# Cross-attention and routed expert feed-forward with LoRA, Winograd-style block products

A Trainium2 kernel in raw Bass, and a series of changes to it. Each change is traced through the code, then its result is given.

After attention and the first expert, the kernel runs STEPS = 14 steps; a step applies one expert to two batches, and at k = SWAP = 7 the other pair of batches takes over, with its transposed activations reloaded from x_spill. Each step has four weight pieces j = 4k to 4k + 3, kept in three rotating slots `piece[j % 3]` of one hand-laid SBUF arena whose tensors share bytes over time. The sync queue loads a piece, the vector engine forms the sums s1 to s4, the scalar engine copies a rounded high part, and the vector engine subtracts to leave the low part. The tensor engine then forms seven block products per piece, which the scalar and vector engines combine into gates, mids and the weighted down projection. All engines are ordered by explicit counting semaphores such as piece_loaded, piece_summed, piece_hi_made, piece_ready and p_mm.

## The inputs

The reference program's inputs, by name, type and shape:

~~~text
x: float32 [4, 512, 512]
ctx_512: float32 [4, 512, 128]
L0_xattn_W_k: float32 [128, 128]
L0_xattn_b_k: float32 [128]
L0_xattn_ln_gamma: float32 [512]
L0_xattn_ln_beta: float32 [512]
L0_ffn_Wg: float32 [8, 512, 512]
L0_ffn_Wu: float32 [8, 512, 512]
L0_ffn_Wd: float32 [8, 512, 512]
L0_ffn_Ga: float32 [2, 512, 64]
L0_ffn_Gb: float32 [2, 64, 512]
L0_ffn_Ua: float32 [2, 512, 64]
L0_ffn_Ub: float32 [2, 64, 512]
L0_ffn_Da: float32 [2, 512, 64]
L0_ffn_Db: float32 [2, 64, 512]
L0_ffn_Wr: float32 [512, 8]
L0_ffn_temperature: float32 [1]
~~~

## The kernel

This version passes the check below. Parts that the changes do not touch are left out, as marked.

~~~python
import math
from contextlib import ExitStack
import concourse.bass as bass
from concourse import mybir
B, S, D = 4, 512, 512
C = 128
E, F, R = 8, 512, 64
P = 128
KT = D // P
FT = F // P
TT = S // P
NBLK = B
LORA_EXPERTS = 2
POSITIONS = E
PLAIN = E - LORA_EXPERTS
PAIRS = ((0, 1), (2, 3))
FIRST_HALF = -1
EARLIER = FT
UNIT_CREDIT = 2
BLOCK_CREDIT = 4
GOLDEN_CENTER = 1.0 / math.e
GOLDEN_LOWER = 0.5 - math.log(4.0 / 3.0)
Z_LOWER = math.log(GOLDEN_LOWER / (1.0 - GOLDEN_LOWER))
Z_UPPER = 2.0 ** -23
SCALE = 512.0 ** -0.5
LN_EPS = 1e-5
SIM_EPS = 1e-6
EPS_OF_VAR = SIM_EPS / SCALE ** 2
ROUTER_STEPS = 14
OUT_BANK = [0, 1]
SIM_BANK = [2, 3, 0, 1]
STEPS = 2 * (POSITIONS - 1)
SWAP = POSITIONS - 1
GATE, UP = 0, 1
BANK_B, BANK_C = 1, 2
COMBO = {1: 2, 2: 3, 3: 7, 4: 1, 5: 4, 6: 5, 7: 6}
C12, C11, C22, C21 = 0, 1, 2, 3
DOWN_ORDER = (0, 2, 1, 3)
LORA_JOBS = ((0, 2), (0, 0), (0, 1), (1, 2), (1, 0), (1, 1))
HALF = S // 2
FIRST, SECOND, WHOLE = slice(0, HALF), slice(HALF, S), slice(0, S)
def xattn_ffn_kernel(nc, x, xT, ctxT, wkT, bk, gamma, beta, wg, wu, wd, loraT, lora, wr, temperature, out):
    fp32 = mybir.dt.float32
    f32r = mybir.dt.float32r
    ALU = mybir.AluOpType
    ACT = mybir.ActivationFunctionType
    AX = mybir.AxisListType
    with ExitStack() as ctx:
        def sb(name, shape, dt=fp32):
            return ctx.enter_context(nc.sbuf_tensor(name, shape, dt))
        def sem(name):
            return ctx.enter_context(nc.semaphore(name))
        arena_at = nc.sbuf_base + (-nc.sbuf_base) % 32
        arena = sb("arena", [P, (32 + 64 + 72 + 16 + 16) * 256])
        KB = 1024
        def at(name, kb, shape, dt=fp32):
            return nc.alloc_sbuf_tensor_at(name, shape, dt, offset=arena_at + int(kb * KB))
# ... lines 58 to 65 left out
        mid_lo = at("mid_lo", 176, [P, FT, S], f32r)
        silu = at("silu", 184, [P, 2, S])
        mid = at("mid", 188, [P, 2, S])
        zt = at("zt", 192, [P, TT, S])
        lora_a, lora_b, lora_w = (at(name, kb, shape) for name, kb, shape in
                                  (("lora_a", 16, [P, S]), ("lora_b", 20, [P, S]), ("lora_w", 24, [P, 4, S])))
        lora_a_split, lora_b_hi, lora_b_lo = (at(name, kb, [P, S], f32r) for name, kb in
                                              (("lora_a_split", 18), ("lora_b_hi", 22), ("lora_b_lo", 20)))
        x_back = at("x_back", 16, [P, 4, 2 * S])
        tx_hi = at("tx_hi", 96, [P, 3, 2 * S], f32r)
        tx_lo = at("tx_lo", 108, [P, 3, 2 * S], f32r)
        tx_sum = at("tx_sum", 108, [P, 3, 2 * S])
        t3_sum = at("t3_sum", 64 + 8, [P, 2 * S])
        piece = [at(f"piece{i}", kb, [P, 8, 2 * P]) for i, kb in enumerate((48, 120, 56))]
        piece_lo = [at(f"piece_lo{i}", kb, [P, 8, 2 * P], f32r) for i, kb in enumerate((48, 120, 56))]
        piece_hi = [at(f"piece_hi{i}", kb, [P, 7, 2 * P], f32r) for i, kb in enumerate((80, 128, 88))]
        wd_raw = at("wd_raw", 160, [P, FT, D])
        wd_lo = at("wd_lo", 160, [P, FT, D], f32r)
        wd_hi = at("wd_hi", 136, [P, FT, D], f32r)
# ... lines 85 to 93 left out
        x_spill = nc.dram_tensor("x_spill", [2, 2, P, KT * S], fp32, kind="Internal").ap()
        x21_spill = nc.dram_tensor("x21_spill", [P, 2 * S], fp32, kind="Internal").ap()
        acc_spill = nc.dram_tensor("acc_spill", [P, 2 * TT * D], fp32, kind="Internal").ap()
        merged = nc.dram_tensor("merged", [LORA_EXPERTS, 3, 512, 512], fp32, kind="Internal").ap()
# ... lines 98 to 125 left out
        rw = sb("rw", [P, B * TT * E])
        def in_raw(first, n):
            return w_raw[:, :, :, :].rearrange("p m k c -> p (m k c)")[:, first * 512:(first + n) * 512]
        x_cols = in_raw(0, 4).rearrange("p (k i) -> p k i", k=4)
# ... lines 130 to 140 left out
        tiles = ctx.enter_context(nc.psum_tensor("tiles", [P, 4, 512], fp32))
        gate_up = ctx.enter_context(nc.psum_tensor("gate_up", [P, 4, 512], fp32))
# ... lines 143 to 206 left out
        x_back_loaded = sem("x_back_loaded")
        x_again = {product: sem(f"x_again{product}") for product in (1, 2, 3)}
        sums_made = sem("sums_made")
        t_made = sem("t_made")
        t_hi_made = sem("t_hi_made")
        x_ready = sem("x_ready")
        acc_stored = sem("acc_stored")
        acc_loaded = sem("acc_loaded")
        piece_loaded = [sem(f"piece_loaded{i}") for i in range(3)]
        piece_summed = [sem(f"piece_summed{i}") for i in range(3)]
        piece_hi_made = sem("piece_hi_made")
        piece_ready = [sem(f"piece_ready{i}") for i in range(3)]
        wd_loaded = sem("wd_loaded")
        wd_hi_made = sem("wd_hi_made")
        wd_ready = sem("wd_ready")
        p_mm = [None] + [sem(f"p{i}_mm") for i in range(1, 8)]
        s1_made = sem("s1_made")
        p5_made = sem("p5_made")
        u2_made = sem("u2_made")
        c_made = [sem(f"c_made{i}") for i in range(3)]
        gates_made = sem("gates_made")
# ... lines 228 to 233 left out
        def reach(eng, s, count):
            if not isinstance(count, int) or count > 0:
                eng.wait_ge(s, count)
        def tile_of(a, t):
            return xacc[:, bass.ds((a * TT + t) * D, D)]
        def plain(ap):
            return ap.bitcast(fp32)
        def logitsT_of(a):
            return logitsT_last if a == B - 1 else logitsT_early
        def first_raw(m):
            return first_raw_all[:, (1 + m) * KT * S:(2 + m) * KT * S].rearrange("p (k i) -> p k i", k=KT)
        def block_of(xT, a):
            return xT[:, a * KT * S:(a + 1) * KT * S].rearrange("p (k i) -> p k i", k=KT)
        def expert_of(k):
            s = 1 + k % SWAP
            return s + LORA_EXPERTS if s < PLAIN else s - PLAIN
        def weights_of(k, m):
            e = expert_of(k)
            return merged[e, m, :, :] if e < LORA_EXPERTS else (wg, wu, wd)[m][e, :, :]
# ... lines 253 to 259 left out
        def gate_bank(j):
            return gate_up[:, 3 * (j % 2), :]
        def rows_of(bank):
            return bank.rearrange("p (h c) -> p h c", h=2)
        block = ctx.enter_context(nc.Block())
        @block.sync
        def _(sp):
            def load_x(a):
                sp.dma_start(xacc[:, a * TT * D:(a + 1) * TT * D].rearrange("p (t c) -> p t c", t=TT),
                             x[a, :, :].rearrange("(t p) c -> p t c", p=P)).then_inc(x_loaded, 16)
            def load_piece(j):
                k, m, f = j // 4, j % 4 // 2, j % 2
                source = weights_of(k, m).rearrange("(k p) f -> p k f", p=P)
                for g, cols in ((0, f + 2), (1, f)):
                    sp.dma_start(piece[j % 3][:, 2 * g:2 * g + 2, :].rearrange("p g (k c) -> p (g k) c", k=2),
                                 source[:, :, cols * P:(cols + 1) * P]).then_inc(piece_loaded[j % 3], 16)
            def load_next_piece(j):
                if j < 4 * STEPS:
                    sp.wait_ge(p_mm[4], j - 2)
                    load_piece(j)
            def load_wd(k):
                sp.dma_start(wd_raw[:, :, :], weights_of(k, 2).rearrange("(k p) f -> p k f", p=P)).then_inc(wd_loaded, 16)
            def load_lora(job):
                e, m = LORA_JOBS[job]
# ... lines 284 to 287 left out
            def store_merged(job):
                e, m = LORA_JOBS[job]
                sp.wait_ge(lora_added, 2 * job + 2)
                sp.dma_start(merged[e, m, :, :].rearrange("(k p) f -> p k f", p=P), lora_w[:, :, :]).then_inc(merged_stored, 16)
            def store_out(i, count):
                sp.wait_ge(d_added, count)
                sp.dma_start(out[i // TT, (i % TT) * P:(i % TT + 1) * P, :], xacc[:, i * D:(i + 1) * D])\
                  .then_inc(stored, 16)
            def load_xT(a):
                sp.dma_start(x_cols, xT[a, :, :].rearrange("(k p) i -> p k i", p=P)).then_inc(xT_loaded, 16)
            def load_context(a):
                sp.dma_start(ctxT_sb, ctxT[a, :, :]).then_inc(ctx_loaded, 16)
# ... lines 300 to 321 left out
                sp.wait_ge(transposed, (a - 1) * TT)
                load_xT(a)
            def store_x(a):
                sp.wait_ge(xT_lo_ready, (a + 1) * TT)
                for part, xT_part in enumerate((xT_hi, xT_lo)):
                    sp.dma_start(x_spill[a - 2, part, :, :], plain(xT_part[:, a * KT * S:(a + 1) * KT * S])).then_inc(x_stored, 16)
            def quadrant(b, part, first):
                return x_spill[b, part, :, first * S:(first + 2) * S]
            def load_back(slot, source):
                sp.dma_start(x_back[:, slot, :], source).then_inc(x_back_loaded, 16)
            store_x(B - 2)
            sp.wait_ge(gu_mm, EARLIER + (B - 1) * FT)
            sp.wait_ge(x_stored, 32)
            load_piece(0)
            store_x(B - 1)
            sp.wait_ge(gu_mm, EARLIER + B * FT)
            load_piece(1)
            sp.wait_ge(x_stored, 64)
            load_piece(2)
            sp.wait_ge(acc_done, BLOCK_CREDIT + B * TT)
# ... lines 342 to 349 left out
            for k in range(1, STEPS):
# ... lines 351 to 368 left out
                if k == SWAP - 1:
                    sp.wait_ge(sums_made, 6)
                    load_back(1, quadrant(0, 0, 0))
                    load_back(3, quadrant(0, 1, 0))
                    sp.dma_start(x21_spill, x_back[:, 2, :]).then_inc(x21_stored, 16)
                load_next_piece(4 * k + 4)
                if k == SWAP - 1:
# ... lines 376 to 379 left out
                if k != SWAP:
                    sp.wait_ge(d_mm, 8 * k)
                    load_wd(k)
                if k == SWAP - 1:
                    sp.wait_ge(sums_made, 8)
                    load_back(2, x21_spill)
                load_next_piece(4 * k + 5)
                if k < len(LORA_JOBS):
                    store_merged(k)
            for i in range(2 * TT):
                store_out(2 * TT + i, 8 * (STEPS - 1) + i + 1)
            sp.wait_ge(stored, 16 * B * TT)
        @block.gpsimd
        def _(pool):
            nc.gpsimd.memset(ident[:, :], 0.0).then_inc(consts_made, 1)
            nc.gpsimd.memset(below[:, :, :], 1.0).then_inc(consts_made, 1)
            nc.gpsimd.memset(neg_half[:, :], -0.5).then_inc(consts_made, 1)
            nc.gpsimd.memset(fold[:, :], 0.0).then_inc(consts_made, 1)
            pool.wait_ge(consts_made, 4)
            nc.gpsimd.affine_select(out=ident[:, :], in_=ident[:, :], compare_op=ALU.not_equal, fill=1.0,
                                    base=0, pattern=[[-1, P]], channel_multiplier=1).then_inc(masks_made, 1)
            nc.gpsimd.affine_select(out=below[:, :, :], in_=below[:, :, :], compare_op=ALU.is_gt, fill=0.0,
                                    base=0, pattern=[[1, E], [-1, E]], channel_multiplier=0).then_inc(masks_made, 1)
            for i in range(2):
                nc.gpsimd.affine_select(out=fold[:, :], in_=fold[:, :], compare_op=ALU.not_equal, fill=1.0,
                                        base=-i * E, pattern=[[-1, E]], channel_multiplier=1).then_inc(masks_made, 1)
                pool.wait_ge(masks_made, i + 3)
            pool.sem_inc(lo_made, UNIT_CREDIT)
            def inverse_root(a, i):
                pool.wait_ge(var_ready[i], a + 2)
                nc.gpsimd.tensor_tensor(rstd[:, i, :], var[:, i, :], neg_half[:, :], ALU.pow)\
                  .then_inc(rstd_ready[i], 1)
            def half_inverse_root(h, i):
                cols = slice(2 * h, 2 * h + 2)
                pool.wait_ge(var_ready[i], h + 1)
                nc.gpsimd.tensor_tensor(rstd[:, i, cols], var[:, i, cols], neg_half[:, cols], ALU.pow)\
                  .then_inc(rstd_ready[i], 1)
            def low_part(n, f, tokens=WHOLE):
                pool.wait_ge(hi_made, n * FT + f + 1 + EARLIER)
                if tokens == WHOLE:
                    pool.wait_ge(down_mm, n * TT + BLOCK_CREDIT)
                nc.gpsimd.tensor_tensor(mid_lo[:, f, tokens], mid[:, f % 2, tokens], plain(mid_hi[:, f, tokens]),
                                        ALU.subtract).then_inc(lo_made, 1)
            def first_gate_up_low_parts(pieces):
                for f in pieces:
                    cols = slice(f * P, (f + 1) * P)
                    pool.wait_ge(w_hi_made, f + 1)
                    for m in range(2):
                        ins = nc.gpsimd.tensor_tensor(w_lo[:, m, :, cols], first_raw(m)[:, :, cols],
                                                      plain(w_hi[:, m, :, cols]), ALU.subtract)
                    ins.then_inc(w_gu_ready, 1)
            def first_down_low_part(k):
                pool.wait_ge(w_hi_made, 5)
                ins = nc.gpsimd.tensor_tensor(w_lo[:, 2, k, :], first_raw(2)[:, k, :], plain(w_hi[:, 2, k, :]), ALU.subtract)
                if k == FT - 1:
                    ins.then_inc(w_d_ready, 1)
            def load_again(b, first, product):
                pool.wait_ge(p_mm[product], 4 * SWAP)
                cols = slice((b * KT + first) * S, (b * KT + first + 2) * S)
                for part, xT_part in enumerate((xT_hi, xT_lo)):
                    pool.dma_start(xT_part[:, cols], x_spill[b, part, :, first * S:(first + 2) * S].bitcast(f32r)).then_inc(x_again[product], 16)
            half_inverse_root(0, 1)
            half_inverse_root(1, 1)
            first_gate_up_low_parts((0,))
            half_inverse_root(0, 2)
            first_gate_up_low_parts((1, 2, 3))
            for f in range(FT):
                low_part(FIRST_HALF, f, FIRST)
                if f == 0:
                    half_inverse_root(1, 2)
                first_down_low_part(f)
            def first_expert(n, tokens=WHOLE):
                low_part(n, 0, tokens)
                inverse_root(n + 1, 1)
                low_part(n, 1, tokens)
                low_part(n, 2, tokens)
                inverse_root(n + 1, 2)
                low_part(n, 3, tokens)
            first_expert(0, SECOND)
            for n in range(1, B - 1):
                first_expert(n)
            for f in range(FT):
                low_part(B - 1, f)
            pool.wait_ge(x_stored, 64)
            load_again(0, 0, 1)
            load_again(1, 2, 3)
            load_again(0, 2, 2)
        @block.scalar
        def _(act):
            act.dma_start(wkT_sb, wkT).then_inc(wk_loaded, 16)
            act.dma_start(bk_col[:, :], bk.rearrange("(d o) -> d o", o=1)).then_inc(bk_loaded, 16)
            act.wait_ge(consts_made, 4)
            nc.scalar.activation(half_less_center[:, :], neg_half[:, 0:1], ACT.Copy, scale=2 * GOLDEN_CENTER - 1)\
              .then_inc(center_made, 1)
            def split_gate_up(g, f, src):
                cols = slice(f * P, (f + 1) * P)
# ... lines 476 to 478 left out
            def split_down(src):
                nc.scalar.activation(w_hi[:, 2, :, :], src(2), ACT.Copy).then_inc(w_hi_made, 1)
            def raw(m):
                return w_raw[:, m, :, :]
# ... lines 483 to 502 left out
            def copy_kvT(a):
                act.wait_ge(kv_mm, 2 * a + 2)
                reach(act, sim_mm, a * TT)
                nc.scalar.activation(kvT, gate_up[:, 3, :], ACT.Identity, bias=bk_col[:, 0:1]).then_inc(kvT_ready, 1)
# ... lines 507 to 525 left out
            def x_high_part(a, t, bank):
                act.wait_ge(transposed, a * TT + t + 1)
                nc.scalar.activation(block_of(xT_hi, a)[:, :, t * P:(t + 1) * P],
                                     bank.rearrange("p (k i) -> p k i", k=KT), ACT.Copy).then_inc(xT_hi_ready, 1)
            def lora_high_parts(q):
                act.wait_ge(lora_loaded, 80 * q + 80)
                nc.scalar.activation(lora_a_split[:, :], lora_a[:, :], ACT.Copy).then_inc(lora_hi, 1)
                nc.scalar.activation(lora_b_hi[:, :], lora_b[:, :], ACT.Copy).then_inc(lora_hi, 1)
# ... lines 534 to 557 left out
            def first_expert(n, more, tokens=WHOLE):
                if more:
                    center_context(n + 2)
                unit(n, 0, tokens)
                router_functions(n)
                unit(n, 1, tokens)
                if tokens == WHOLE:
                    exps(n + 1, PAIRS[0])
                if more:
                    copy_kv(n + 2)
                    copy_kvT(n + 2)
                if tokens == SECOND:
                    exps(n + 1, PAIRS[0])
                exps(n + 1, PAIRS[1])
                if more:
                    copy_outT(n + 2, tiles)
                unit(n, 2, tokens)
                unit(n, 3, tokens)
                for t in range(TT):
                    x_high_part(n + 1, t, gate_up[:, t, :])
# ... lines 578 to 580 left out
            unit(B - 1, 0)
            unit(B - 1, 1)
            router_functions(B - 1)
            unit(B - 1, 2)
            def t_high_part(to, source, made):
                act.wait_ge(t_made, made)
                nc.scalar.activation(to, source, ACT.Copy).then_inc(t_hi_made, 1)
            def piece_high_part(j):
                if j < 4 * STEPS:
                    act.wait_ge(piece_summed[j % 3], 4 * (j // 3) + 4)
                    nc.scalar.activation(piece_hi[j % 3][:, :, :], piece[j % 3][:, 1:8, :], ACT.Copy)\
                       .then_inc(piece_hi_made, 1)
            def wd_high_part(k):
                act.wait_ge(wd_loaded, 16 * k + 16)
                nc.scalar.activation(wd_hi[:, :, :], wd_raw[:, :, :], ACT.Copy).then_inc(wd_hi_made, 1)
            def copy_p1(j):
                act.wait_ge(p_mm[1], j + 1)
                reach(act, c_made[C11], j)
                nc.scalar.activation(s1_sb[:, :], gate_bank(j), ACT.Copy).then_inc(s1_made, 1)
            def copy_p5(j):
                act.wait_ge(p_mm[5], j + 1)
                reach(act, c_made[C22], j)
                nc.scalar.activation(p5_sb[:, :], gate_up[:, BANK_B, :], ACT.Copy).then_inc(p5_made, 1)
            def copy_u2(j):
                act.wait_ge(p_mm[6], j + 1)
                reach(act, c_made[C12], j)
                nc.scalar.activation(u2_sb, rows_of(gate_bank(j)), ACT.Copy).then_inc(u2_made, 1)
            def gate_silu(k, m, c):
                j = 4 * k + m
                if c == C21:
                    act.wait_ge(p_mm[4], j + 1)
                    nc.scalar.activation(gates[m][:, c, :], gate_bank(j), ACT.Silu).then_inc(gates_made, 1)
                else:
                    act.wait_ge(c_made[c], j + 1)
                    nc.scalar.activation(gates[m][:, c, :], gates[m][:, c, :], ACT.Silu).then_inc(gates_made, 1)
            def mid_high_part(k, m, c):
                act.wait_ge(mids_made, 8 * k + 4 * m + c + 1)
                h, f = 1 if c in (C12, C22) else 0, m if c in (C12, C11) else m + 2
                nc.scalar.activation(mids_hi[h][:, f, :], mids[h][:, f, :], ACT.Copy).then_inc(mids_hi_made, 1)
# ... lines 620 to 626 left out
            piece_high_part(1)
            act.wait_ge(x_stored, 64)
            for k in range(STEPS):
                j = 4 * k
                lora = k < len(LORA_JOBS)
                if k == SWAP:
                    mid_high_part(k - 1, 1, C12)
                    mid_high_part(k - 1, 1, C11)
                    act.wait_ge(p_mm[5], j)
                    t_high_part(tx_hi[:, 1, :], x_back[:, 1, :], 5)
                    mid_high_part(k - 1, 1, C22)
                    act.wait_ge(p_mm[6], j)
                    t_high_part(tx_hi[:, 2, :], x_back[:, 3, :], 7)
                    mid_high_part(k - 1, 1, C21)
                    act.wait_ge(p_mm[7], j)
                    t_high_part(xT_hi[:, KT * S:KT * S + 2 * S], x_back[:, 0, :], 6)
                    act.wait_ge(p_mm[4], j)
                    t_high_part(tx_hi[:, 0, :], x_back[:, 2, :], 8)
                    piece_high_part(j + 1)
# ... lines 646 to 702 left out
        def _(dve):
            dve.sem_inc(mid_made, UNIT_CREDIT)
            dve.sem_inc(acc_done, BLOCK_CREDIT)
            def set_eps(i, half, eps):
                nc.vector.memset(var[:, i, 2 * half:2 * half + 2], eps).then_inc(eps_set[i], 1)
# ... lines 708 to 741 left out
            def context_sum(a):
                dve.wait_ge(ctx_loaded, 16 * a + 16)
                reach(dve, ctx_centered_made, a)
                nc.vector.tensor_reduce(neg_ctx_sum[:, :], ctxT_sb, AX.X, ALU.add, negate=True).then_inc(ctx_sum_made, 1)
# ... lines 746 to 766 left out
            def read_scores(ts):
                for t in ts:
                    nc.vector.scalar_tensor_tensor(zt[:, t, :], tiles[:, SIM_BANK[t], :], mv2[:, t, 0:1], gamma_sb[:, :],
                                                   ALU.subtract, ALU.mult).then_inc(sim_read, 1)
            def sim_norm(a, pair, rstd_count=None):
                dve.wait_ge(rstd_ready[1], a + 2 if rstd_count is None else rstd_count)
                for t in pair:
                    dve.wait_ge(sim_read, a * TT + t + 1)
                    nc.vector.scalar_tensor_tensor(zt[:, t, :], zt[:, t, :], rstd[:, 1, t:t + 1], beta_sb[:, :],
                                                   ALU.mult, ALU.add).then_inc(z_ready, 1)
            def row_maxima(a, pair):
                for t in pair:
# ... lines 779 to 781 left out
            def add_attention(a, ts=range(TT)):
                for t in ts:
# ... lines 784 to 786 left out
                    nc.vector.scalar_tensor_tensor(tile_of(a, t), zt[:, t, :], rsum[:, t:t + 1], tile_of(a, t),
                                                   ALU.mult, ALU.add).then_inc(x2_ready, 1)
            def ln2_stats(a):
                dve.wait_ge(x2_ready, a * TT + TT)
# ... lines 791 to 794 left out
            def read_logitsT(a, banks):
                dve.wait_ge(logitsT_mm, a + 1)
                nc.vector.tensor_scalar(logitsT_of(a), banks[0:2 * E, 2, :], inv_temp[0:2 * E, 0:1], None, ALU.mult)\
                  .then_inc(logitsT_read, 1)
# ... lines 799 to 808 left out
                def over_experts(v):
                    return v[:, :, None].broadcast_to([P, TT, E])
# ... lines 811 to 844 left out
            def accumulate(n, b, s):
                for t in range(TT):
                    dve.wait_ge(down_mm, n * TT + t + 1 + BLOCK_CREDIT)
                    nc.vector.scalar_tensor_tensor(tile_of(b, t), tiles[:, t, :],
                                                   rw[:, bass.ds((b * TT + t) * E + s, 1)], tile_of(b, t),
                                                   ALU.mult, ALU.add).then_inc(acc_done, 1)
            def split_gate_up(g, f, src):
                cols = slice(f * P, (f + 1) * P)
# ... lines 853 to 861 left out
            def raw(m):
                return w_raw[:, m, :, :]
            def lora_a_low_part(job):
                dve.wait_ge(lora_hi, 2 * job + 2)
                nc.vector.tensor_tensor(lora_a_split[R:2 * R, :], lora_a[R:2 * R, :], plain(lora_a_split[R:2 * R, :]),
                                        ALU.subtract).then_inc(lora_a_split_done, 1)
            def add_lora(job):
                dve.wait_ge(lora_mm, job + 1)
                for h in range(2):
                    part = lora_w[:, 2 * h:2 * h + 2, :]
                    nc.vector.tensor_tensor(part, part, tiles[:, 2 * h:2 * h + 2, :], ALU.add).then_inc(lora_added, 1)
            def piece_sums(j):
                if j >= 4 * STEPS:
                    return
                w = piece[j % 3]
                a21, a22, a11, a12, s1, s2, s3, s4 = (w[:, i, :] for i in range(8))
                dve.wait_ge(piece_loaded[j % 3], 32 * (j // 3 + 1))
                nc.vector.tensor_tensor(s1, a21, a22, ALU.add).then_inc(piece_summed[j % 3], 1)
                nc.vector.tensor_tensor(s3, a11, a21, ALU.subtract).then_inc(piece_summed[j % 3], 1)
                dve.wait_ge(piece_summed[j % 3], 4 * (j // 3) + 1)
                nc.vector.tensor_tensor(s2, s1, a11, ALU.subtract).then_inc(piece_summed[j % 3], 1)
                dve.wait_ge(piece_summed[j % 3], 4 * (j // 3) + 3)
                nc.vector.tensor_tensor(s4, a12, s2, ALU.subtract).then_inc(piece_summed[j % 3], 1)
            def piece_low_part(j):
                if j >= 4 * STEPS:
                    return
                dve.wait_ge(piece_hi_made, j + 1)
                for first, last in ((1, 5), (5, 8)):
                    ins = nc.vector.tensor_tensor(piece_lo[j % 3][:, first:last, :], piece[j % 3][:, first:last, :],
                                                  plain(piece_hi[j % 3][:, first - 1:last - 1, :]), ALU.subtract)
                ins.then_inc(piece_ready[j % 3], 1)
            def wd_low_part(k):
                dve.wait_ge(wd_hi_made, k + 1)
                for h in range(2):
                    part = slice(2 * h, 2 * h + 2)
                    ins = nc.vector.tensor_tensor(wd_lo[:, part, :], wd_raw[:, part, :], plain(wd_hi[:, part, :]),
                                                  ALU.subtract)
                ins.then_inc(wd_ready, 1)
            def c_target(k, which, m, c):
                if which == GATE:
# ... lines 902 to 904 left out
            def combine(k, which, m, c):
                j = 4 * k + 2 * which + m
                target = c_target(k, which, m, c)
                if c == C12:
                    dve.wait_ge(u2_made, j + 1)
                    dve.wait_ge(p_mm[3], j + 1)
                    ins = nc.vector.tensor_tensor(rows_of(target), u2_sb, rows_of(gate_up[:, BANK_B, :]), ALU.add)
                elif c == C11:
                    dve.wait_ge(s1_made, j + 1)
                    dve.wait_ge(p_mm[2], j + 1)
                    ins = nc.vector.tensor_tensor(target, s1_sb[:, :], gate_up[:, BANK_C, :], ALU.add)
                else:
                    dve.wait_ge(p5_made, j + 1)
                    dve.wait_ge(p_mm[7], j + 1)
                    ins = nc.vector.tensor_tensor(target, p5_sb[:, :], gate_bank(j), ALU.add)
                ins.then_inc(c_made[c], 1)
            def make_mid(k, m, c):
                j = 4 * k + 2 + m
                target = c_target(k, UP, m, c)
                dve.wait_ge(gates_made, 8 * k + 4 * m + c + 1)
                if c == C21:
                    dve.wait_ge(p_mm[4], j + 1)
                    nc.vector.tensor_tensor(target, gates[m][:, c, :], gate_bank(j), ALU.mult).then_inc(mids_made, 1)
                else:
                    dve.wait_ge(c_made[c], j + 1)
                    nc.vector.tensor_tensor(target, gates[m][:, c, :], target, ALU.mult).then_inc(mids_made, 1)
            def add_down(k, h):
                b, s = 2 * (k // SWAP) + h, 1 + k % SWAP
                for t in range(TT):
                    dve.wait_ge(d_mm, 8 * k + 4 * h + t + 1)
                    nc.vector.scalar_tensor_tensor(tile_of(b, t), tiles[:, t, :],
                                                   rw[:, (b * TT + t) * E + s:(b * TT + t) * E + s + 1], tile_of(b, t),
                                                   ALU.mult, ALU.add).then_inc(d_added, 1)
            def difference(to, left, right):
                nc.vector.tensor_tensor(to, left, right, ALU.subtract).then_inc(t_made, 1)
            def t_low_part(made, to, source, hi):
                dve.wait_ge(t_hi_made, made)
                nc.vector.tensor_tensor(to, source, plain(hi), ALU.subtract).then_inc(x_ready, 1)
            t3 = slice(KT * S, KT * S + 2 * S)
            def x_sum(to, a, first):
                cols = slice((a * KT + first) * S, (a * KT + first + 2) * S)
                nc.vector.tensor_tensor(tx_sum[:, to, :], plain(xT_hi[:, cols]), plain(xT_lo[:, cols]), ALU.add)\
                  .then_inc(sums_made, 1)
            def back_sum(to, other, loaded):
                dve.wait_ge(x_back_loaded, 16 * loaded)
                nc.vector.tensor_tensor(x_back[:, to, :], x_back[:, to, :], x_back[:, other, :], ALU.add).then_inc(sums_made, 1)
            def mid_low_part(k, m, c):
                dve.wait_ge(mids_hi_made, 8 * k + 4 * m + c + 1)
                h, f = 1 if c in (C12, C22) else 0, m if c in (C12, C11) else m + 2
                nc.vector.tensor_tensor(mids_lo[h][:, f, :], mids[h][:, f, :], plain(mids_hi[h][:, f, :]), ALU.subtract)\
                  .then_inc(mids_lo_made, 1)
            def lora_b_low_part(job):
                nc.vector.tensor_tensor(lora_b_lo[:, :], lora_b[:, :], plain(lora_b_hi[:, :]), ALU.subtract)\
                  .then_inc(lora_b_split_done, 1)
# ... lines 959 to 972 left out
            def scores_of(t):
                return tiles[:, SIM_BANK[t], :]
            def x_of(t):
                return tile_of(0, t)
# ... lines 977 to 1004 left out
            def first_expert(n, more, tokens=WHOLE):
                a = n + 1
                if more:
                    context_sum(a + 1)
                x_stats(a)
                unit(n, 0, tokens)
                read_logitsT(n, gate_up)
                sim_scores(a, logits_of=n)
                if tokens == SECOND:
                    unit(n, 1, tokens)
                sim_norm(a, PAIRS[0])
                row_maxima(a, PAIRS[0])
                if tokens == WHOLE:
                    unit(n, 1, tokens)
                sim_norm(a, PAIRS[1])
                row_maxima(a, PAIRS[1])
                add_attention(a)
                unit(n, 2, tokens)
                ln2_stats(a)
                unit(n, 3, tokens)
                dve.wait_ge(rstd_ready[2], a + 2)
                for t in range(TT):
                    normalise(a, t, more)
                dve.wait_ge(w_gu_ready, 4)
                dve.wait_ge(w_d_ready, 1)
                for t in range(TT):
                    x_low_part(a, t, gate_up[:, t, :])
                router(n)
                dve.wait_ge(rw_ready, n + 1)
                accumulate(n, n, 0)
# ... lines 1035 to 1069 left out
            for k in range(STEPS):
# ... lines 1071 to 1078 left out
                if k == SWAP:
                    dve.wait_ge(x_back_loaded, 16 * 9)
                    dve.wait_ge(t_made, 7)
                    difference(x_back[:, 2, :], x_back[:, 2, :], x_back[:, 3, :])
# ... lines 1083 to 1087 left out
                    t_low_part(7, xT_lo[:, t3], x_back[:, 0, :], xT_hi[:, t3])
                    piece_sums(j + 1)
                    t_low_part(8, tx_lo[:, 0, :], x_back[:, 2, :], tx_hi[:, 0, :])
                    piece_low_part(j + 1)
                    add_down(k - 1, 0)
                    add_down(k - 1, 1)
                elif k > 0:
                    mid_low_part(k - 1, 1, C22)
                    make_mid(k - 1, 1, C21)
                    piece_sums(j + 1)
                if k in (0, SWAP):
                    for c in (C12, C11, C22):
                        combine(k, GATE, 0, c)
                    piece_sums(j + 2)
                    piece_low_part(j + 2)
                    combine(k, GATE, 1, C12)
                    combine(k, GATE, 1, C11)
                    wd_low_part(k)
                    combine(k, GATE, 1, C22)
                    piece_sums(j + 3)
                    if lora:
                        lora_a_low_part(k)
                        lora_b_low_part(k)
                    combine(k, UP, 0, C12)
                    piece_low_part(j + 3)
                else:
                    combine(k, GATE, 0, C12)
                    mid_low_part(k - 1, 1, C21)
                    combine(k, GATE, 0, C11)
                    combine(k, GATE, 0, C22)
                    piece_low_part(j + 1)
                    piece_sums(j + 2)
                    piece_low_part(j + 2)
                    if k == SWAP - 1:
                        back_sum(0, 1, 4)
                        back_sum(2, 3, 4)
                    if k == SWAP + 1:
                        dve.wait_ge(acc_loaded, 16)
                    add_down(k - 1, 0)
                    piece_sums(j + 3)
                    combine(k, GATE, 1, C12)
                    combine(k, GATE, 1, C11)
                    piece_low_part(j + 3)
                    combine(k, GATE, 1, C22)
                    if k == SWAP - 1:
                        back_sum(1, 3, 6)
                        dve.wait_ge(sums_made, 7)
                        difference(x_back[:, 1, :], x_back[:, 0, :], x_back[:, 1, :])
                        back_sum(3, 2, 8)
                        dve.wait_ge(sums_made, 8)
                        difference(x_back[:, 0, :], x_back[:, 3, :], x_back[:, 0, :])
                        dve.wait_ge(t_made, 6)
                        difference(x_back[:, 3, :], x_back[:, 3, :], x_back[:, 1, :])
                    add_down(k - 1, 1)
                    if lora:
                        lora_a_low_part(k)
                        lora_b_low_part(k)
                    piece_sums(j + 4)
                    combine(k, UP, 0, C12)
                if k == 0:
                    dve.wait_ge(down_mm, BLOCK_CREDIT + B * TT)
                combine(k, UP, 0, C11)
                make_mid(k, 0, C12)
                combine(k, UP, 0, C22)
                make_mid(k, 0, C11)
                mid_low_part(k, 0, C12)
                make_mid(k, 0, C22)
                mid_low_part(k, 0, C11)
                if k in (0, SWAP):
                    if lora:
                        add_lora(k)
                    mid_low_part(k, 0, C22)
                    piece_sums(j + 4)
                    make_mid(k, 0, C21)
                    piece_low_part(j + 4)
                else:
                    piece_low_part(j + 4)
                    mid_low_part(k, 0, C22)
                    wd_low_part(k)
                    if lora:
                        add_lora(k)
                    make_mid(k, 0, C21)
                combine(k, UP, 1, C12)
                mid_low_part(k, 0, C21)
                combine(k, UP, 1, C11)
                make_mid(k, 1, C12)
            k = STEPS - 1
            combine(k, UP, 1, C22)
# ... lines 1176 to 1185 left out
        def _(pe):
            pe.sem_inc(down_mm, BLOCK_CREDIT)
            def three_passes(dst, w_h, w_l, x_h, x_l, first, last):
                nc.tensor.matmul(dst, w_h, x_h, start=first, stop=False)
                nc.tensor.matmul(dst, w_h, x_l, start=False, stop=False)
                return nc.tensor.matmul(dst, w_l, x_h, start=False, stop=last)
# ... lines 1192 to 1197 left out
            def project_kvT(a):
                nc.tensor.matmul(gate_up[:, 3, :], wkT_sb, ctxT_sb, start=True, stop=True).then_inc(kv_mm, 1)
# ... lines 1200 to 1215 left out
            def transpose_x2(a, t, bank):
                pe.wait_ge(xn_ready, a * TT + t + 1)
                transpose_tile(bank, xn[t])
# ... lines 1219 to 1261 left out
            def low_rank(job):
# ... lines 1263 to 1272 left out
                ins.then_inc(lora_mm, 1)
            def product(j, i, dst, first=False, last=False):
                hi, lo = piece_hi[j % 3], piece_lo[j % 3]
                for kt in range(2):
# ... lines 1277 to 1281 left out
                    ins = nc.tensor.matmul(dst, w_h, x_l, start=False, stop=last and kt == 1, skip_group_check=True)
                ins.then_inc(p_mm[i], 1)
            def fourth(j):
                pe.wait_ge(c_made[C22], j + 1)
                product(j, 4, gate_bank(j), last=True)
            def quad(j, pending):
                k = j // 4
                swap = k == SWAP and j % 4 == 0
                start = j == 0
                pe.wait_ge(piece_ready[j % 3], j // 3 + 1)
                if j >= 2:
                    before = j - 2
                    if before % 4 < 2:
                        pe.wait_ge(gates_made, 8 * (before // 4) + 4 * (before % 4) + 4)
                    else:
                        pe.wait_ge(mids_made, 8 * (before // 4) + 4 * (before % 4 - 2) + 4)
                if swap:
                    pe.wait_ge(x_again[1], 32)
                product(j, 1, gate_bank(j), first=True)
                reach(pe, c_made[C12], j)
# ... lines 1302 to 1315 left out
                if swap:
                    pe.wait_ge(x_again[3], 32)
                product(j, 3, gate_up[:, BANK_B, :], last=True)
                reach(pe, c_made[C11], j)
                if swap:
                    pe.wait_ge(x_again[2], 32)
                product(j, 2, gate_up[:, BANK_C, :], first=True, last=True)
                pe.wait_ge(u2_made, j + 1)
# ... lines 1324 to 1332 left out
            def down_half(k, h, pending):
                pe.wait_ge(wd_ready, k + 1)
                r = 2 * k + h
                if r == 0:
# ... lines 1337 to 1376 left out
            def first_expert(n, more, tokens=WHOLE):
                a = n + 1
                unit(n, n, 0, tokens, n * TT + TT)
                pe.wait_ge(wr_split_done, 1)
                pe.wait_ge(mid_made, n * FT + EARLIER + UNIT_CREDIT)
                route(n, gate_up)
                pe.wait_ge(acc_done, n * TT + BLOCK_CREDIT)
                scores(a, 0)
                scores(a, 1)
                logits(n, gate_up)
                scores(a, 2)
                scores(a, 3)
                pe.wait_ge(logits_read, n + 1)
                unit(n, n, 1, tokens)
                unit(n, n, 2, tokens)
                if more:
                    pe.wait_ge(mid_made, n * FT + 2 + EARLIER + UNIT_CREDIT)
                    pe.wait_ge(ctx_loaded, 16 * a + 32)
                    project_kv(a + 1)
                    project_kvT(a + 1)
                    pe.wait_ge(sim_read, a * TT + TT)
                    for h in range(2):
                        x_times_kv(a + 1, h, tiles)
                    pe.wait_ge(kvT_ready, a + 2)
                unit(n, n, 3, tokens)
                if more:
                    pe.wait_ge(outT_ready, 2 * a + 4)
                pe.wait_ge(w_d_ready, 1)
                pe.wait_ge(sim_read, a * TT + TT)
                down(n, 0)
                down(n, 1)
                pe.wait_ge(mid_made, a * FT + EARLIER + UNIT_CREDIT)
                for t in range(TT):
                    transpose_x2(a, t, gate_up[:, t, :])
                down(n, 2)
                down(n, 3)
# ... lines 1413 to 1446 left out
def kernel(**inputs):
# ... lines 1448 to 1451 left out
    def ffn(name):
        return _np.asarray(inputs["L0_ffn_" + name])
# ... lines 1454 to 1469 left out
    for name, value in given.items():
        a = _np.ascontiguousarray(value)
        arrays[f"in_{name}_dram"] = a
        args.append(nc.dram_tensor(f"in_{name}_dram", a.shape, _mybir.dt.from_np(a.dtype), kind="ExternalInput").ap())
    args.append(nc.dram_tensor("out_0_dram", (B, S, D), _mybir.dt.float32, kind="ExternalOutput").ap())
# ... lines 1475 to 1478 left out
~~~

## The check

Each version is built for the chip and then run in the instruction-level simulator with its race detector on. The run must end, and the outputs must be finite and agree with the reference within bounds. A version can fail by a data race (a PSUM bank conflict among them), a semaphore race, a deadlock, NaN or inf, wrong values, a read of memory that it has not written, or a refusal by the build. The simulator fills memory that was never written with NaN and refuses most reads of bytes that still belong to an earlier tile.

## Change 1, to the kernel above

~~~diff
--- before.py
+++ after.py
@@ -72,6 +72,8 @@
         lora_a_split, lora_b_hi, lora_b_lo = (at(name, kb, [P, S], f32r) for name, kb in
                                               (("lora_a_split", 18), ("lora_b_hi", 22), ("lora_b_lo", 20)))
         x_back = at("x_back", 16, [P, 4, 2 * S])
+        xT_hi_again = at("xT_hi_again", 32, [P, B * KT * S])
+        xT_lo_again = at("xT_lo_again", 64, [P, B * KT * S])
         tx_hi = at("tx_hi", 96, [P, 3, 2 * S], f32r)
         tx_lo = at("tx_lo", 108, [P, 3, 2 * S], f32r)
         tx_sum = at("tx_sum", 108, [P, 3, 2 * S])
@@ -213,9 +215,9 @@
         acc_stored = sem("acc_stored")
         acc_loaded = sem("acc_loaded")
         piece_loaded = [sem(f"piece_loaded{i}") for i in range(3)]
-        piece_summed = [sem(f"piece_summed{i}") for i in range(3)]
+        piece_summed = sem("piece_summed")
         piece_hi_made = sem("piece_hi_made")
-        piece_ready = [sem(f"piece_ready{i}") for i in range(3)]
+        piece_ready = sem("piece_ready")
         wd_loaded = sem("wd_loaded")
         wd_hi_made = sem("wd_hi_made")
         wd_ready = sem("wd_ready")
@@ -329,6 +331,11 @@
                 return x_spill[b, part, :, first * S:(first + 2) * S]
             def load_back(slot, source):
                 sp.dma_start(x_back[:, slot, :], source).then_inc(x_back_loaded, 16)
+            def load_again(b, first, product):
+                sp.wait_ge(p_mm[product], 4 * SWAP)
+                cols = slice((b * KT + first) * S, (b * KT + first + 2) * S)
+                for part, xT_part in enumerate((xT_hi_again, xT_lo_again)):
+                    sp.dma_start(xT_part[:, cols], quadrant(b, part, first)).then_inc(x_again[product], 16)
             store_x(B - 2)
             sp.wait_ge(gu_mm, EARLIER + (B - 1) * FT)
             sp.wait_ge(x_stored, 32)
@@ -386,6 +393,10 @@
                 load_next_piece(4 * k + 5)
                 if k < len(LORA_JOBS):
                     store_merged(k)
+                if k == SWAP - 1:
+                    load_again(0, 0, 1)
+                    load_again(1, 2, 3)
+                    load_again(0, 2, 2)
             for i in range(2 * TT):
                 store_out(2 * TT + i, 8 * (STEPS - 1) + i + 1)
             sp.wait_ge(stored, 16 * B * TT)
@@ -433,11 +444,6 @@
                 ins = nc.gpsimd.tensor_tensor(w_lo[:, 2, k, :], first_raw(2)[:, k, :], plain(w_hi[:, 2, k, :]), ALU.subtract)
                 if k == FT - 1:
                     ins.then_inc(w_d_ready, 1)
-            def load_again(b, first, product):
-                pool.wait_ge(p_mm[product], 4 * SWAP)
-                cols = slice((b * KT + first) * S, (b * KT + first + 2) * S)
-                for part, xT_part in enumerate((xT_hi, xT_lo)):
-                    pool.dma_start(xT_part[:, cols], x_spill[b, part, :, first * S:(first + 2) * S].bitcast(f32r)).then_inc(x_again[product], 16)
             half_inverse_root(0, 1)
             half_inverse_root(1, 1)
             first_gate_up_low_parts((0,))
@@ -460,10 +466,6 @@
                 first_expert(n)
             for f in range(FT):
                 low_part(B - 1, f)
-            pool.wait_ge(x_stored, 64)
-            load_again(0, 0, 1)
-            load_again(1, 2, 3)
-            load_again(0, 2, 2)
         @block.scalar
         def _(act):
             act.dma_start(wkT_sb, wkT).then_inc(wk_loaded, 16)
@@ -587,7 +589,7 @@
                 nc.scalar.activation(to, source, ACT.Copy).then_inc(t_hi_made, 1)
             def piece_high_part(j):
                 if j < 4 * STEPS:
-                    act.wait_ge(piece_summed[j % 3], 4 * (j // 3) + 4)
+                    act.wait_ge(piece_summed, 4 * j + 4)
                     nc.scalar.activation(piece_hi[j % 3][:, :, :], piece[j % 3][:, 1:8, :], ACT.Copy)\
                        .then_inc(piece_hi_made, 1)
             def wd_high_part(k):
@@ -876,12 +878,12 @@
                 w = piece[j % 3]
                 a21, a22, a11, a12, s1, s2, s3, s4 = (w[:, i, :] for i in range(8))
                 dve.wait_ge(piece_loaded[j % 3], 32 * (j // 3 + 1))
-                nc.vector.tensor_tensor(s1, a21, a22, ALU.add).then_inc(piece_summed[j % 3], 1)
-                nc.vector.tensor_tensor(s3, a11, a21, ALU.subtract).then_inc(piece_summed[j % 3], 1)
-                dve.wait_ge(piece_summed[j % 3], 4 * (j // 3) + 1)
-                nc.vector.tensor_tensor(s2, s1, a11, ALU.subtract).then_inc(piece_summed[j % 3], 1)
-                dve.wait_ge(piece_summed[j % 3], 4 * (j // 3) + 3)
-                nc.vector.tensor_tensor(s4, a12, s2, ALU.subtract).then_inc(piece_summed[j % 3], 1)
+                nc.vector.tensor_tensor(s1, a21, a22, ALU.add).then_inc(piece_summed, 1)
+                nc.vector.tensor_tensor(s3, a11, a21, ALU.subtract).then_inc(piece_summed, 1)
+                dve.wait_ge(piece_summed, 4 * j + 1)
+                nc.vector.tensor_tensor(s2, s1, a11, ALU.subtract).then_inc(piece_summed, 1)
+                dve.wait_ge(piece_summed, 4 * j + 3)
+                nc.vector.tensor_tensor(s4, a12, s2, ALU.subtract).then_inc(piece_summed, 1)
             def piece_low_part(j):
                 if j >= 4 * STEPS:
                     return
@@ -889,7 +891,7 @@
                 for first, last in ((1, 5), (5, 8)):
                     ins = nc.vector.tensor_tensor(piece_lo[j % 3][:, first:last, :], piece[j % 3][:, first:last, :],
                                                   plain(piece_hi[j % 3][:, first - 1:last - 1, :]), ALU.subtract)
-                ins.then_inc(piece_ready[j % 3], 1)
+                ins.then_inc(piece_ready, 1)
             def wd_low_part(k):
                 dve.wait_ge(wd_hi_made, k + 1)
                 for h in range(2):
@@ -1288,7 +1290,7 @@
                 k = j // 4
                 swap = k == SWAP and j % 4 == 0
                 start = j == 0
-                pe.wait_ge(piece_ready[j % 3], j // 3 + 1)
+                pe.wait_ge(piece_ready, j + 1)
                 if j >= 2:
                     before = j - 2
                     if before % 4 < 2:
~~~

The change reissues the x_spill reloads from the sync queue through new fp32 views xT_hi_again and xT_lo_again, and replaces the per-slot piece_summed and piece_ready semaphores with single counters. Two things are to be checked: whether the views write the bytes that the swap-step matmuls read, in a form valid as their f32r operands, and whether load_again's p_mm waits depend only on sync loads issued earlier.

Each view is a separate `at` allocation of B * KT * S = 8192 fp32, 32 KB, so they cover 32-64 KB and 64-96 KB. A block of xT_hi is 8 KB; `load_piece(0)`, at 48 KB, waits until block 2 is stored and `load_piece(2)`, at 56 KB, until block 3 is, which puts xT_hi itself at 32 KB.

At j = 28 `quad` waits on `x_again[1]`, then `product(j, 1, gate_bank(j), first=True)` reads the reloaded x. The diff leaves that operand on xT_hi and xT_lo, yet the first reload, columns 0 to 1024, is written as xT_hi_again. A matmul through xT_hi therefore reads bytes that belong to another tensor, and the simulator refuses it. `plain` only bitcasts one tensor; this is a second one. On a chip the bytes would hold the same bits, so only the simulator's rule is broken.

The `p_mm[product]` waits ask for 28, the products of pieces 0 to 27. At k = 6 `load_next_piece(4 * k + 4)` and `load_next_piece(4 * k + 5)`, pieces 28 and 29, stand ahead of them on sync. Those waits close no circle.

Verdict: it reads memory that it has not written, or goes out of bounds.

Result: the version read memory that it had not written, or went out of bounds.

~~~text
RuntimeError: Attempt to read data for sbuf tensor xT_hi_50 (id: 8) accessed memory that's potentially conflicting with
  - xT_hi_again_68 (line 57, 
~~~

## Change 2, to the kernel above

This one passes the check and is taken as given; some later changes start from it.

~~~diff
--- before.py
+++ after.py
@@ -438,6 +438,33 @@
                 cols = slice((b * KT + first) * S, (b * KT + first + 2) * S)
                 for part, xT_part in enumerate((xT_hi, xT_lo)):
                     pool.dma_start(xT_part[:, cols], x_spill[b, part, :, first * S:(first + 2) * S].bitcast(f32r)).then_inc(x_again[product], 16)
+            def piece_sums(j):
+                if j >= 4 * STEPS:
+                    return
+                w = piece[j % 3]
+                a21, a22, a11, a12, s1, s2, s3, s4 = (w[:, i, :] for i in range(8))
+                pool.wait_ge(piece_loaded[j % 3], 32 * (j // 3 + 1))
+                nc.gpsimd.tensor_tensor(s1, a21, a22, ALU.add).then_inc(piece_summed[j % 3], 1)
+                nc.gpsimd.tensor_tensor(s3, a11, a21, ALU.subtract).then_inc(piece_summed[j % 3], 1)
+                pool.wait_ge(piece_summed[j % 3], 4 * (j // 3) + 1)
+                nc.gpsimd.tensor_tensor(s2, s1, a11, ALU.subtract).then_inc(piece_summed[j % 3], 1)
+                pool.wait_ge(piece_summed[j % 3], 4 * (j // 3) + 3)
+                nc.gpsimd.tensor_tensor(s4, a12, s2, ALU.subtract).then_inc(piece_summed[j % 3], 1)
+            def piece_low_part(j):
+                if j >= 4 * STEPS:
+                    return
+                pool.wait_ge(piece_hi_made, j + 1)
+                for first, last in ((1, 5), (5, 8)):
+                    ins = nc.gpsimd.tensor_tensor(piece_lo[j % 3][:, first:last, :], piece[j % 3][:, first:last, :],
+                                                  plain(piece_hi[j % 3][:, first - 1:last - 1, :]), ALU.subtract)
+                ins.then_inc(piece_ready[j % 3], 1)
+            def wd_low_part(k):
+                pool.wait_ge(wd_hi_made, k + 1)
+                for h in range(2):
+                    part = slice(2 * h, 2 * h + 2)
+                    ins = nc.gpsimd.tensor_tensor(wd_lo[:, part, :], wd_raw[:, part, :], plain(wd_hi[:, part, :]),
+                                                  ALU.subtract)
+                ins.then_inc(wd_ready, 1)
             half_inverse_root(0, 1)
             half_inverse_root(1, 1)
             first_gate_up_low_parts((0,))
~~~

## Change 3, on top of change 2

~~~diff
--- before.py
+++ after.py
@@ -488,9 +488,25 @@
             for f in range(FT):
                 low_part(B - 1, f)
             pool.wait_ge(x_stored, 64)
-            load_again(0, 0, 1)
-            load_again(1, 2, 3)
-            load_again(0, 2, 2)
+            for k in range(STEPS):
+                j = 4 * k
+                if k == SWAP:
+                    load_again(0, 0, 1)
+                    load_again(1, 2, 3)
+                    load_again(0, 2, 2)
+                if k not in (0, SWAP):
+                    piece_sums(j + 1)
+                    piece_low_part(j + 1)
+                piece_sums(j + 2)
+                piece_low_part(j + 2)
+                if k in (0, SWAP):
+                    wd_low_part(k)
+                piece_sums(j + 3)
+                piece_low_part(j + 3)
+                piece_sums(j + 4)
+                piece_low_part(j + 4)
+                if k not in (0, SWAP):
+                    wd_low_part(k)
         @block.scalar
         def _(act):
             act.dma_start(wkT_sb, wkT).then_inc(wk_loaded, 16)
@@ -1121,7 +1137,6 @@
                 elif k > 0:
                     mid_low_part(k - 1, 1, C22)
                     make_mid(k - 1, 1, C21)
-                    piece_sums(j + 1)
                 if k in (0, SWAP):
                     for c in (C12, C11, C22):
                         combine(k, GATE, 0, c)
@@ -1136,25 +1151,19 @@
                         lora_a_low_part(k)
                         lora_b_low_part(k)
                     combine(k, UP, 0, C12)
-                    piece_low_part(j + 3)
                 else:
                     combine(k, GATE, 0, C12)
                     mid_low_part(k - 1, 1, C21)
                     combine(k, GATE, 0, C11)
                     combine(k, GATE, 0, C22)
-                    piece_low_part(j + 1)
-                    piece_sums(j + 2)
-                    piece_low_part(j + 2)
                     if k == SWAP - 1:
                         back_sum(0, 1, 4)
                         back_sum(2, 3, 4)
                     if k == SWAP + 1:
                         dve.wait_ge(acc_loaded, 16)
                     add_down(k - 1, 0)
-                    piece_sums(j + 3)
                     combine(k, GATE, 1, C12)
                     combine(k, GATE, 1, C11)
-                    piece_low_part(j + 3)
                     combine(k, GATE, 1, C22)
                     if k == SWAP - 1:
                         back_sum(1, 3, 6)
@@ -1169,7 +1178,6 @@
                     if lora:
                         lora_a_low_part(k)
                         lora_b_low_part(k)
-                    piece_sums(j + 4)
                     combine(k, UP, 0, C12)
                 if k == 0:
                     dve.wait_ge(down_mm, BLOCK_CREDIT + B * TT)
@@ -1184,13 +1192,9 @@
                     if lora:
                         add_lora(k)
                     mid_low_part(k, 0, C22)
-                    piece_sums(j + 4)
                     make_mid(k, 0, C21)
-                    piece_low_part(j + 4)
                 else:
-                    piece_low_part(j + 4)
                     mid_low_part(k, 0, C22)
-                    wd_low_part(k)
                     if lora:
                         add_lora(k)
                     make_mid(k, 0, C21)
~~~

The change adds a gpsimd loop over STEPS that runs piece_sums, piece_low_part, wd_low_part and, at SWAP, load_again, and deletes several of the vector engine's calls. Two things are to be checked: whether each piece and each wd_raw is processed by exactly one engine at k in (0, SWAP), and whether load_again's p_mm waits can be met by work queued ahead of them on gpsimd.

At k = 0 the gpsimd loop runs piece_sums(2), piece_low_part(2), wd_low_part(0) and piece_sums(3). The vector branch `if k in (0, SWAP):` still holds `piece_sums(j + 2)`, `piece_low_part(j + 2)`, `wd_low_part(k)` and `piece_sums(j + 3)`. Pieces 2 and 3, then 30 and 31, and both steps' wd_raw are handled twice.

Both copies of piece_sums(2) open on `piece_loaded[2]` >= 32, and no wait puts one behind the other. Gpsimd's `s2` subtraction reads s1, index 4 of piece[2]; the vector copy's first add writes that s1 with no wait on the read. That is a data race. A second fault is the count: two s1 and two s3 increments already make the 4 that piece_high_part(2) awaits, before s2 and s4 exist, and wd_ready gets 2 for one step. piece_sums(2) is the first doubled call on both engines, so its collision comes first.

`load_again` waits for 4 * SWAP = 28, the products of pieces 0 to 27. Steps 0 to 6 queue pieces 2, 3, 4 and so on up to 28 ahead of it on gpsimd, so that place holds.

Verdict: it fails with a data race.

Result: the version failed with a data race.

~~~text
RaceCondition: Single-core race (core 0)
WRITE(piece2_74) without proper synchronization with prior op READ(piece2_74) which is Pool instruction #58, but this WRITE is only synchronized with Pool instructions through #55.
Prior Instruction I-546 :  PL TensorTensor wait:S[piece_summed2]>=1 out=[dt.float32@piece2_74_set+1280:[[2048, 128], [1, 256]]] in=[dt.float32@piece2_74_set+1024:[[2048, 128], [1, 256]], dt.float32@piece2_74_set+512:[[2048, 128], [1, 256]]] op=AluOpType.subtract  update:S[piece_summed2]++1
Current Instruction I-3264 : DVE TensorTensor wait:S[piece_loaded2]>=32 out=[dt.float32@piece2_74_set+1024:[[2048, 128], [1, 256]]] in=[dt.float32@piece2_74_set:[[2048, 128], [1, 256]], dt.float32@piece2_74_set+256:[[2048, 128], [1, 256]]] op=AluOpType.add  update:S[piece_summed2]++1
~~~

## Change 4, on top of change 2

~~~diff
--- before.py
+++ after.py
@@ -488,9 +488,25 @@
             for f in range(FT):
                 low_part(B - 1, f)
             pool.wait_ge(x_stored, 64)
-            load_again(0, 0, 1)
-            load_again(1, 2, 3)
-            load_again(0, 2, 2)
+            for k in range(STEPS):
+                j = 4 * k
+                if k == SWAP:
+                    load_again(0, 0, 1)
+                    load_again(1, 2, 3)
+                    load_again(0, 2, 2)
+                if k not in (0, SWAP):
+                    piece_sums(j + 1)
+                    piece_low_part(j + 1)
+                piece_sums(j + 2)
+                piece_low_part(j + 2)
+                if k in (0, SWAP):
+                    wd_low_part(k)
+                piece_sums(j + 3)
+                piece_low_part(j + 3)
+                piece_sums(j + 4)
+                piece_low_part(j + 4)
+                if k not in (0, SWAP):
+                    wd_low_part(k)
         @block.scalar
         def _(act):
             act.dma_start(wkT_sb, wkT).then_inc(wk_loaded, 16)
@@ -1125,36 +1141,26 @@
                 if k in (0, SWAP):
                     for c in (C12, C11, C22):
                         combine(k, GATE, 0, c)
-                    piece_sums(j + 2)
-                    piece_low_part(j + 2)
                     combine(k, GATE, 1, C12)
                     combine(k, GATE, 1, C11)
-                    wd_low_part(k)
                     combine(k, GATE, 1, C22)
-                    piece_sums(j + 3)
                     if lora:
                         lora_a_low_part(k)
                         lora_b_low_part(k)
                     combine(k, UP, 0, C12)
-                    piece_low_part(j + 3)
                 else:
                     combine(k, GATE, 0, C12)
                     mid_low_part(k - 1, 1, C21)
                     combine(k, GATE, 0, C11)
                     combine(k, GATE, 0, C22)
-                    piece_low_part(j + 1)
-                    piece_sums(j + 2)
-                    piece_low_part(j + 2)
                     if k == SWAP - 1:
                         back_sum(0, 1, 4)
                         back_sum(2, 3, 4)
                     if k == SWAP + 1:
                         dve.wait_ge(acc_loaded, 16)
                     add_down(k - 1, 0)
-                    piece_sums(j + 3)
                     combine(k, GATE, 1, C12)
                     combine(k, GATE, 1, C11)
-                    piece_low_part(j + 3)
                     combine(k, GATE, 1, C22)
                     if k == SWAP - 1:
                         back_sum(1, 3, 6)
@@ -1169,7 +1175,6 @@
                     if lora:
                         lora_a_low_part(k)
                         lora_b_low_part(k)
-                    piece_sums(j + 4)
                     combine(k, UP, 0, C12)
                 if k == 0:
                     dve.wait_ge(down_mm, BLOCK_CREDIT + B * TT)
@@ -1184,13 +1189,9 @@
                     if lora:
                         add_lora(k)
                     mid_low_part(k, 0, C22)
-                    piece_sums(j + 4)
                     make_mid(k, 0, C21)
-                    piece_low_part(j + 4)
                 else:
-                    piece_low_part(j + 4)
                     mid_low_part(k, 0, C22)
-                    wd_low_part(k)
                     if lora:
                         add_lora(k)
                     make_mid(k, 0, C21)
~~~

The change adds a gpsimd loop over STEPS that runs piece_sums, piece_low_part, wd_low_part and, at SWAP, load_again, and deletes several of the vector engine's calls. Two things are to be checked: whether load_again's p_mm waits can be met by work queued ahead of them on gpsimd, and whether piece_sums(j + 1) runs on exactly one engine at every k.

At k = 7 `load_again` waits for p_mm[1], p_mm[3] and p_mm[2] to reach 4 * SWAP = 28, the products of pieces 0 to 27. Ahead of it on gpsimd, k = 0 prepares pieces 2, 3 and 4, and k = 1 to 6 prepare 4k + 1 to 4k + 4, ending at piece 28. No piece those products need stands behind the wait, so this place holds.

The vector branch `elif k > 0:` keeps `piece_sums(j + 1)`, while the loop calls it under `if k not in (0, SWAP):`. At k = 1 both engines sum piece 5, in slot 2, and each copy opens on `piece_loaded[2]` >= 64. Gpsimd's s2 reads s1, index 4 of piece[2]; the vector copy's first add writes s1. The vector call just ahead, `make_mid(k - 1, 1, C21)`, waits for step 0's gates and product 4 of piece 3, neither of which follows gpsimd's sums of piece 5. The write is unordered against the read: a data race.

The count breaks too: from 4, two s1 and two s3 increments give the 8 that piece_high_part(5) awaits, with s2 and s4 unwritten. That fault needs these same unordered copies, so the race is met first.

Verdict: it fails with a data race.

Result: the version failed with a data race.

~~~text
RaceCondition: Single-core race (core 0)
WRITE(piece2_74) without proper synchronization with prior op READ(piece2_74) which is Pool instruction #78, but this WRITE is only synchronized with Pool instructions through #75.
Prior Instruction I-579 :  PL TensorTensor wait:S[piece_summed2]>=5 out=[dt.float32@piece2_74_set+1280:[[2048, 128], [1, 256]]] in=[dt.float32@piece2_74_set+1024:[[2048, 128], [1, 256]], dt.float32@piece2_74_set+512:[[2048, 128], [1, 256]]] op=AluOpType.subtract  update:S[piece_summed2]++1
Current Instruction I-3336 : DVE TensorTensor wait:S[piece_loaded2]>=64 out=[dt.float32@piece2_74_set+1024:[[2048, 128], [1, 256]]] in=[dt.float32@piece2_74_set:[[2048, 128], [1, 256]], dt.float32@piece2_74_set+256:[[2048, 128], [1, 256]]] op=AluOpType.add  update:S[piece_summed2]++1
~~~

## Change 5, to the kernel above

~~~diff
--- before.py
+++ after.py
@@ -72,6 +72,8 @@
         lora_a_split, lora_b_hi, lora_b_lo = (at(name, kb, [P, S], f32r) for name, kb in
                                               (("lora_a_split", 18), ("lora_b_hi", 22), ("lora_b_lo", 20)))
         x_back = at("x_back", 16, [P, 4, 2 * S])
+        xT_hi_again = at("xT_hi_again", 32, [P, B * KT * S])
+        xT_lo_again = at("xT_lo_again", 64, [P, B * KT * S])
         tx_hi = at("tx_hi", 96, [P, 3, 2 * S], f32r)
         tx_lo = at("tx_lo", 108, [P, 3, 2 * S], f32r)
         tx_sum = at("tx_sum", 108, [P, 3, 2 * S])
@@ -213,9 +215,9 @@
         acc_stored = sem("acc_stored")
         acc_loaded = sem("acc_loaded")
         piece_loaded = [sem(f"piece_loaded{i}") for i in range(3)]
-        piece_summed = [sem(f"piece_summed{i}") for i in range(3)]
+        piece_summed = sem("piece_summed")
         piece_hi_made = sem("piece_hi_made")
-        piece_ready = [sem(f"piece_ready{i}") for i in range(3)]
+        piece_ready = sem("piece_ready")
         wd_loaded = sem("wd_loaded")
         wd_hi_made = sem("wd_hi_made")
         wd_ready = sem("wd_ready")
@@ -587,7 +589,7 @@
                 nc.scalar.activation(to, source, ACT.Copy).then_inc(t_hi_made, 1)
             def piece_high_part(j):
                 if j < 4 * STEPS:
-                    act.wait_ge(piece_summed[j % 3], 4 * (j // 3) + 4)
+                    act.wait_ge(piece_summed, 4 * j + 4)
                     nc.scalar.activation(piece_hi[j % 3][:, :, :], piece[j % 3][:, 1:8, :], ACT.Copy)\
                        .then_inc(piece_hi_made, 1)
             def wd_high_part(k):
@@ -876,12 +878,12 @@
                 w = piece[j % 3]
                 a21, a22, a11, a12, s1, s2, s3, s4 = (w[:, i, :] for i in range(8))
                 dve.wait_ge(piece_loaded[j % 3], 32 * (j // 3 + 1))
-                nc.vector.tensor_tensor(s1, a21, a22, ALU.add).then_inc(piece_summed[j % 3], 1)
-                nc.vector.tensor_tensor(s3, a11, a21, ALU.subtract).then_inc(piece_summed[j % 3], 1)
-                dve.wait_ge(piece_summed[j % 3], 4 * (j // 3) + 1)
-                nc.vector.tensor_tensor(s2, s1, a11, ALU.subtract).then_inc(piece_summed[j % 3], 1)
-                dve.wait_ge(piece_summed[j % 3], 4 * (j // 3) + 3)
-                nc.vector.tensor_tensor(s4, a12, s2, ALU.subtract).then_inc(piece_summed[j % 3], 1)
+                nc.vector.tensor_tensor(s1, a21, a22, ALU.add).then_inc(piece_summed, 1)
+                nc.vector.tensor_tensor(s3, a11, a21, ALU.subtract).then_inc(piece_summed, 1)
+                dve.wait_ge(piece_summed, 4 * j + 1)
+                nc.vector.tensor_tensor(s2, s1, a11, ALU.subtract).then_inc(piece_summed, 1)
+                dve.wait_ge(piece_summed, 4 * j + 3)
+                nc.vector.tensor_tensor(s4, a12, s2, ALU.subtract).then_inc(piece_summed, 1)
             def piece_low_part(j):
                 if j >= 4 * STEPS:
                     return
@@ -889,7 +891,7 @@
                 for first, last in ((1, 5), (5, 8)):
                     ins = nc.vector.tensor_tensor(piece_lo[j % 3][:, first:last, :], piece[j % 3][:, first:last, :],
                                                   plain(piece_hi[j % 3][:, first - 1:last - 1, :]), ALU.subtract)
-                ins.then_inc(piece_ready[j % 3], 1)
+                ins.then_inc(piece_ready, 1)
             def wd_low_part(k):
                 dve.wait_ge(wd_hi_made, k + 1)
                 for h in range(2):
@@ -1288,7 +1290,7 @@
                 k = j // 4
                 swap = k == SWAP and j % 4 == 0
                 start = j == 0
-                pe.wait_ge(piece_ready[j % 3], j // 3 + 1)
+                pe.wait_ge(piece_ready, j + 1)
                 if j >= 2:
                     before = j - 2
                     if before % 4 < 2:
~~~

The change turns the three-slot piece_summed and piece_ready semaphores into single counters with thresholds in j, and declares fp32 tensors xT_hi_again and xT_lo_again at fixed arena offsets. Two things are to be checked: whether piece_sums and piece_low_part run in rising j, so that each threshold stands for its own piece, and whether declaring the two tensors leaves the other buffers' placement and accesses valid.

The sums of pieces 0 and 1 are in lines left out, ahead of piece 2: at k = 0 `combine(k, GATE, 1, C12)` needs piece 1's products, and no lines are left out between `piece_sums(j + 2)` and it. In the printed vector loop, k = 0 sums pieces 2, 3, 4; k = 1 sums 5, 6, 7, 8; at SWAP the calls are 29, then 30, 31, 32. piece_low_part follows in the same rising order, so piece j finds 4 * j increments of piece_summed before its own. The Trainium skill's page "PSUM — Partial Sum Buffer" states that the VectorE queue is strict FIFO, so 4 * j + 1 means this piece's s1, 4 * j + 3 its s2, and the scalar engine's 4 * j + 4 all four. piece_ready rises once per piece, matching `j + 1` in quad; the totals are 224 and 56 over 4 * STEPS = 56 pieces. Slot reuse still rests on `sp.wait_ge(p_mm[4], j - 2)`, which is untouched.

The two tensors are 32 KB each, at explicit offsets 32 and 64 KB of a 200 KB arena. `at` passes that offset, so no other tensor moves. Sharing bytes is already the arena's practice: piece[0] and piece_lo[0] both sit at 48. The diff adds no access through either new name, so no bytes come to belong to them and every read through xT_hi or piece stays valid.

Verdict: it passes the check.

Result: the version passed the check.

## Change 6, to the kernel above

~~~diff
--- before.py
+++ after.py
@@ -1094,7 +1094,6 @@
                 elif k > 0:
                     mid_low_part(k - 1, 1, C22)
                     make_mid(k - 1, 1, C21)
-                    piece_sums(j + 1)
                 if k in (0, SWAP):
                     for c in (C12, C11, C22):
                         combine(k, GATE, 0, c)
~~~

The change deletes the vector engine's piece_sums(j + 1) call from the branch taken when k is neither 0 nor SWAP. Two things are to be checked: whether piece_summed still reaches the count for which piece_high_part(j + 1) waits, and whether s1 to s4 of that piece are written before piece_high_part and piece_low_part read them.

At k = 1, j = 4, the deleted call was the one that summed piece 5, slot 5 % 3 = 2. piece_summed[2] stands at 4 from piece 2. `piece_high_part(5)` waits for 4 * (5 // 3) + 4 = 8, and the next sums on slot 2 belong to piece 8, the call `piece_sums(j + 4)` later in this same vector step.

The vector engine first meets `piece_low_part(j + 1)`, which waits for piece_hi_made >= 6. Pieces 0 to 4 supply five. The sixth needs piece 5's high part, stuck at 4 of 8, or that of piece 6 or later, whose sums are queued behind this wait; the Trainium skill's PSUM page makes the VectorE queue strict FIFO. The vector engine waits for the scalar engine, which waits for sums only the vector engine can make. quad(5) then lacks piece_ready[2] >= 2, and load_next_piece(8) lacks p_mm[4] >= 6.

Indices 4 to 7 of piece[2] are the second fault: `load_piece` fills only indices 0 to 3, so they hold piece 2's low parts instead of s1 to s4. The wait above stops the scalar engine before it reads them, so the kernel deadlocks.

Verdict: it deadlocks.

Result: the version deadlocked.

~~~text
DeadlockException: Deadlock detected!
simulate(): machine quiescent with 23 timeline(s) still parked — deadlock:
  core 0 I-176: parked on SemWait { wait: SyncWait { sync_type: semaphore, id: 203, ant_name: Some("p4_mm"), wait_mode: sem_ge_imm, wait_value: Some(6), wait_reg: None }, receive_overhead_ns: 0 }
  core 0 I-2808: parked on SemWait { wait: SyncWait { sync_type: semaphore, id: 193, ant_name: Some("piece_hi_made"), wait_mode: sem_ge_imm, wait_value: Some(6), wait_reg: None }, receive_overhead_ns: 7 }
  core 0 I-2809: parked on DeviceAcquire { device: Engine { engine: DVE, component: WAIT_STAGE }, role: OTHER, parts: DeviceParts { mask: 65535, mode: 0 } }
  core 0 I-2811: parked on DeviceAcquire { device: Engine { engine: DVE, component: WAIT_STAGE }, role: OTHER, parts: DeviceParts { mask: 65535, mode: 0 } }
[cut]
~~~
